# Attention phase: the per-block max split moves to GpSimd, the lifted rows go through an SBUF staging row, and the V copies and residual add are re-timed

A Trainium2 kernel in raw Bass, reviewed for correctness before it was run.

## The reference

~~~python
import numpy as np
import jax
import jax.numpy as jnp
def _softmax(x, axis=-1):
    return jax.nn.softmax(x, axis=axis)
def _gelu(x):
    return jax.nn.gelu(x, approximate=True)
def _silu(x):
    return jax.nn.silu(x)
def _sigmoid(x):
    return jax.nn.sigmoid(x)
def _layernorm(x, axis=-1, eps=1e-05):
    m = jnp.mean(x, axis=axis, keepdims=True)
    v = jnp.var(x, axis=axis, keepdims=True)
    return (x - m) / jnp.sqrt(v + eps)
def _scatter_add(tgt, idx, src, axis=0):
    return tgt.at[idx].add(src)
def _segment_sum(src, seg, n):
    return jax.ops.segment_sum(src, seg, n)
kernel_name = 'mk_hybrid_d1_jaxref_r4_156df9'
def setup_inputs(seed: int=0):
    np.random.seed(seed)
    _w = jnp.asarray
    def _L0_attn_a_setup():
        import jax, jax.numpy as jnp
        import numpy as np
        B, S, E, H = (4, 512, 256, 16)
        DH = E // H
        key = jax.random.key(seed)
        kx, kq, kk, kv = jax.random.split(key, 4)
        scale = 1.0 / np.sqrt(E)
        x = jax.random.normal(kx, (B, S, E), dtype=jnp.float32)
        Wq = jax.random.uniform(kq, (H, E, DH), dtype=jnp.float32, minval=-scale, maxval=scale)
        Wk = jax.random.uniform(kk, (H, E, DH), dtype=jnp.float32, minval=-scale, maxval=scale)
        Wv = jax.random.uniform(kv, (H, E, DH), dtype=jnp.float32, minval=-scale, maxval=scale)
        return {'x': x, 'Wq': Wq, 'Wk': Wk, 'Wv': Wv}
    _L0_attn_a_in = _L0_attn_a_setup()
    def _L0_attn_b_setup():
        import jax, jax.numpy as jnp
        import numpy as np
        B, S, D = (4, 512, 256)
        EXPAND = 2
        D_INNER = EXPAND * D
        D_CONV = 4
        N_EXPERTS = 8
        TOP_K = 2
        ROUTER_HIDDEN = 128
        def _simple_ssm(h, in_w, cw, cb, out_w):
            zx = jnp.einsum('bsd,ed->bse', h, in_w)
            z, x = jnp.split(zx, 2, axis=-1)
            xc = jnp.transpose(x, (0, 2, 1))
            xc = jax.lax.conv_general_dilated(xc, cw, window_strides=(1,), padding=((D_CONV - 1, 0),), feature_group_count=D_INNER, dimension_numbers=('NCH', 'OIH', 'NCH'))
            xc = xc + cb[None, :, None]
            x = jnp.transpose(xc, (0, 2, 1))
            x = jax.nn.silu(x) * jax.nn.silu(z)
            return jnp.einsum('bse,de->bsd', x, out_w)
        def _forward(hidden_states, in_proj_w, conv_w, conv_b, out_proj_w, router_w1, router_w2):
            rh = jax.nn.silu(jnp.einsum('bsd,hd->bsh', hidden_states, router_w1))
            logits = jnp.einsum('bsh,eh->bse', rh, router_w2)
            probs = jax.nn.softmax(logits, axis=-1)
            rw, sel = jax.lax.top_k(probs, TOP_K)
            rw = rw / jnp.sum(rw, axis=-1, keepdims=True)
            comb = jnp.sum(jax.nn.one_hot(sel, N_EXPERTS, dtype=rw.dtype) * rw[..., None], axis=2)
            expert_outs = jax.vmap(_simple_ssm, in_axes=(None, 0, 0, 0, 0))(hidden_states, in_proj_w, conv_w, conv_b, out_proj_w)
            return jnp.einsum('ebsd,bse->bsd', expert_outs, comb)
        key = jax.random.key(seed)
        ks = jax.random.split(key, 8)
        s = lambda fan_in: 1.0 / np.sqrt(fan_in)
        hidden_states = jax.random.normal(ks[0], (B, S, D), dtype=jnp.float32)
        in_proj_w = jax.random.uniform(ks[1], (N_EXPERTS, 2 * D_INNER, D), minval=-s(D), maxval=s(D), dtype=jnp.float32)
        conv_w = jax.random.uniform(ks[2], (N_EXPERTS, D_INNER, 1, D_CONV), minval=-s(D_CONV), maxval=s(D_CONV), dtype=jnp.float32)
        conv_b = jax.random.uniform(ks[3], (N_EXPERTS, D_INNER), minval=-s(D_CONV), maxval=s(D_CONV), dtype=jnp.float32)
        out_proj_w = jax.random.uniform(ks[4], (N_EXPERTS, D, D_INNER), minval=-s(D_INNER), maxval=s(D_INNER), dtype=jnp.float32)
        router_w1 = jax.random.uniform(ks[5], (ROUTER_HIDDEN, D), minval=-s(D), maxval=s(D), dtype=jnp.float32)
        router_w2 = jax.random.uniform(ks[6], (N_EXPERTS, ROUTER_HIDDEN), minval=-s(ROUTER_HIDDEN), maxval=s(ROUTER_HIDDEN), dtype=jnp.float32)
        return {'hidden_states': hidden_states, 'in_proj_w': in_proj_w, 'conv_w': conv_w, 'conv_b': conv_b, 'out_proj_w': out_proj_w, 'router_w1': router_w1, 'router_w2': router_w2}
    _L0_attn_b_in = _L0_attn_b_setup()
    def _L0_ffn_setup():
        import jax, jax.numpy as jnp
        import numpy as np
        EPS = 1e-05
        @jax.custom_vjp
        def ste_quantize(w):
            scale = jnp.maximum(jnp.mean(jnp.abs(w)), EPS)
            return jnp.clip(jnp.round(w / scale), -1.0, 1.0)
        def _ste_fwd(w):
            return (ste_quantize(w), None)
        def _ste_bwd(_, g):
            return (g,)
        ste_quantize.defvjp(_ste_fwd, _ste_bwd)
        key = jax.random.key(seed)
        k1, k2 = jax.random.split(key)
        x = jax.random.normal(k1, (8, 2048, 256), dtype=jnp.float32)
        weight = jax.random.normal(k2, (256, 256), dtype=jnp.float32) * 0.02
        return {'x': x, 'weight': weight}
    _L0_ffn_in = _L0_ffn_setup()
    _d = {'L0_attn_a_x': _L0_attn_a_in['x'], 'L0_attn_a_Wq': _L0_attn_a_in['Wq'], 'L0_attn_a_Wk': _L0_attn_a_in['Wk'], 'L0_attn_a_Wv': _L0_attn_a_in['Wv'], 'L0_attn_b_in_proj_w': _L0_attn_b_in['in_proj_w'], 'L0_attn_b_conv_w': _L0_attn_b_in['conv_w'], 'L0_attn_b_conv_b': _L0_attn_b_in['conv_b'], 'L0_attn_b_out_proj_w': _L0_attn_b_in['out_proj_w'], 'L0_attn_b_router_w1': _L0_attn_b_in['router_w1'], 'L0_attn_b_router_w2': _L0_attn_b_in['router_w2'], 'L0_ffn_weight': _L0_ffn_in['weight']}
    _x0 = _d['L0_attn_a_x']
    _d['L0_attn_a_x'] = jax.random.normal(jax.random.fold_in(jax.random.key(seed), 1), (2, 2048, 256), dtype=_x0.dtype)
    del _x0
    return _d
def reference(L0_attn_a_x, L0_attn_a_Wq, L0_attn_a_Wk, L0_attn_a_Wv, L0_attn_b_in_proj_w, L0_attn_b_conv_w, L0_attn_b_conv_b, L0_attn_b_out_proj_w, L0_attn_b_router_w1, L0_attn_b_router_w2, L0_ffn_weight):
    def _L0_attn_a_ref(x, Wq, Wk, Wv):
        import jax, jax.numpy as jnp
        import numpy as np
        B, S, E, H = (4, 512, 256, 16)
        DH = E // H
        b, s, e = x.shape
        h, _, dh = Wq.shape
        q = jnp.einsum('bse,hed->bhsd', x, Wq)
        k = jnp.einsum('bse,hed->bhsd', x, Wk)
        v = jnp.einsum('bse,hed->bhsd', x, Wv)
        scores = jnp.einsum('bhsd,bhtd->bhst', q, k) / jnp.sqrt(jnp.asarray(dh, x.dtype))
        causal = jnp.tril(jnp.ones((s, s), dtype=bool))
        scores = jnp.where(causal, scores, jnp.asarray(-jnp.inf, x.dtype))
        attn = jax.nn.softmax(scores, axis=-1)
        out = jnp.einsum('bhst,bhtd->bhsd', attn, v)
        return out.transpose(0, 2, 1, 3).reshape(b, s, h * dh)
    def _L0_attn_b_ref(hidden_states, in_proj_w, conv_w, conv_b, out_proj_w, router_w1, router_w2):
        import jax, jax.numpy as jnp
        import numpy as np
        B, S, D = (4, 512, 256)
        EXPAND = 2
        D_INNER = EXPAND * D
        D_CONV = 4
        N_EXPERTS = 8
        TOP_K = 2
        ROUTER_HIDDEN = 128
        def _simple_ssm(h, in_w, cw, cb, out_w):
            zx = jnp.einsum('bsd,ed->bse', h, in_w)
            z, x = jnp.split(zx, 2, axis=-1)
            xc = jnp.transpose(x, (0, 2, 1))
            xc = jax.lax.conv_general_dilated(xc, cw, window_strides=(1,), padding=((D_CONV - 1, 0),), feature_group_count=D_INNER, dimension_numbers=('NCH', 'OIH', 'NCH'))
            xc = xc + cb[None, :, None]
            x = jnp.transpose(xc, (0, 2, 1))
            x = jax.nn.silu(x) * jax.nn.silu(z)
            return jnp.einsum('bse,de->bsd', x, out_w)
        def _forward(hidden_states, in_proj_w, conv_w, conv_b, out_proj_w, router_w1, router_w2):
            rh = jax.nn.silu(jnp.einsum('bsd,hd->bsh', hidden_states, router_w1))
            logits = jnp.einsum('bsh,eh->bse', rh, router_w2)
            probs = jax.nn.softmax(logits, axis=-1)
            rw, sel = jax.lax.top_k(probs, TOP_K)
            rw = rw / jnp.sum(rw, axis=-1, keepdims=True)
            comb = jnp.sum(jax.nn.one_hot(sel, N_EXPERTS, dtype=rw.dtype) * rw[..., None], axis=2)
            expert_outs = jax.vmap(_simple_ssm, in_axes=(None, 0, 0, 0, 0))(hidden_states, in_proj_w, conv_w, conv_b, out_proj_w)
            return jnp.einsum('ebsd,bse->bsd', expert_outs, comb)
        return _forward(hidden_states, in_proj_w, conv_w, conv_b, out_proj_w, router_w1, router_w2)
    def _L0_ffn_ref(x, weight):
        import jax, jax.numpy as jnp
        import numpy as np
        EPS = 1e-05
        @jax.custom_vjp
        def ste_quantize(w):
            scale = jnp.maximum(jnp.mean(jnp.abs(w)), EPS)
            return jnp.clip(jnp.round(w / scale), -1.0, 1.0)
        def _ste_fwd(w):
            return (ste_quantize(w), None)
        def _ste_bwd(_, g):
            return (g,)
        ste_quantize.defvjp(_ste_fwd, _ste_bwd)
        w_ternary = ste_quantize(weight)
        scale = jnp.maximum(jnp.mean(jnp.abs(weight)), EPS)
        return jnp.einsum('bsi,oi->bso', x, w_ternary * scale)
    x = L0_attn_a_x
    x = x + _L0_attn_a_ref(_layernorm(x, axis=-1), L0_attn_a_Wq, L0_attn_a_Wk, L0_attn_a_Wv)
    x = x + _L0_ffn_ref(_layernorm(x, axis=-1), L0_ffn_weight)
    x = x + _L0_attn_b_ref(_layernorm(x, axis=-1), L0_attn_b_in_proj_w, L0_attn_b_conv_w, L0_attn_b_conv_b, L0_attn_b_out_proj_w, L0_attn_b_router_w1, L0_attn_b_router_w2)
    x = x + _L0_ffn_ref(_layernorm(x, axis=-1), L0_ffn_weight)
    return x
_drawn_inputs = setup_inputs
def setup_inputs(seed=0):
    import zlib
    import numpy as np
    out = dict(_drawn_inputs(seed))
    spreads = {}
    factors = {'L0_attn_a_Wq': 3.489, 'L0_attn_a_Wk': 3.42, 'L0_attn_b_conv_b': 2.915}
    for name, (base, spread) in spreads.items():
        noise = np.random.default_rng([zlib.crc32(name.encode()), seed]).standard_normal(out[name].shape)
        drawn = base * np.exp(spread * noise) if base else spread * noise
        out[name] = jnp.asarray(drawn.astype(out[name].dtype))
    for name, factor in factors.items():
        out[name] = (out[name] * factor).astype(out[name].dtype)
    return out
~~~

## The kernel before

This version passed the check below.

Parts that the change does not touch are left out, as marked.

~~~python
from contextlib import ExitStack
import numpy as np
import concourse.bass as bass
from concourse import mybir
F32 = mybir.dt.float32
F32R = mybir.dt.float32r
BF16 = mybir.dt.bfloat16
ALU = mybir.AluOpType
ACT = mybir.ActivationFunctionType
AX = mybir.AxisListType
P = 128
BATCH, SEQ, EMB = 2, 2048, 256
TOK = BATCH * SEQ
TILES = TOK // P
SBLK = TOK // 512
KC = EMB // P
HEADS, DH = 16, 16
GRP = 4
NGRP = HEADS // GRP
QBLK = SEQ // 512
KTILES = SEQ // P
EXPERTS, INNER, TAPS, RH = 8, 512, 4, 128
CCH = INNER // P
EPS = 1e-5
SCORE_SCALE = float(DH) ** -0.5
NEG = -1e30
SPLIT_Q = (0, 0, 0, 1, 1, 2)
SPLIT_K = (0, 1, 2, 0, 1, 0)
QK_ROWS = DH * len(SPLIT_Q)
MAX_ROWS = 3 * GRP
S_ROWS = QK_ROWS + MAX_ROWS
def steps(eng, n):
    yield 0
    with eng.Fori(1, n) as i:
        yield i
def first(i):
    return isinstance(i, int) and i == 0
class Chain:
    def __init__(self, eng, sem, base=0):
        self.eng, self.sem, self.base, self.n = eng, sem, base, 0
    def __call__(self, ins):
        ins.then_inc(self.sem, 1)
        self.n += 1
        self.eng.wait_ge(self.sem, self.base + self.n)
def pipeline(eng, step):
    with eng.Fori(0, SBLK // 2 - 2) as h:
        for j in range(2):
            step(h * 2 + j, j, 3)
    for i in range(SBLK - 4, SBLK):
        step(i, i % 2, SBLK - 1 - i)
class Norm:
    def __init__(self, env, name, sb, ps, used=None, per=1, outputs=None):
        sem = env["sem"]
        self.used, self.per = used, per
# ... lines 55 to 59 left out
        self.xn = sb("xn", [P, 2, 4, EMB])
        if outputs is None:
            self.xt_hi = sb("xt_hi", [P, 2, KC, 512], F32R)
            self.xt_lo = sb("xt_lo", [P, 2, KC, 512], F32R)
# ... lines 64 to 68 left out
    def hi(self, i, j):
        return self.xt_hi[:, j] if self.outputs is None else self.outputs[0][:, :, bass.ds(i * 512, 512)]
    def lo(self, i, j):
        return self.xt_lo[:, j] if self.outputs is None else self.outputs[1][:, :, bass.ds(i * 512, 512)]
    def constants(self, pool):
        for buf, value in ((self.eps, EPS), (self.nhalf, -0.5), (self.threehalf, 1.5), (self.power, -0.5)):
            pool.memset(buf[:], value).then_inc(self.set_s, 1)
        pool.wait_ge(self.set_s, 4)
    def root_of(self, pool, i, j):
        link = Chain(pool, self.root_chain_s, i * 6)
        y, sq, sc = self.root[:, j], self.sq[:, j], self.scaled[:, j]
        pool.wait_ge(self.var_ready_s, i + 1)
# ... lines 81 to 85 left out
        link(pool.tensor_tensor(sq, sq, self.threehalf[:], ALU.add))
        pool.tensor_tensor(self.rstd[:, j], y, sq, ALU.mult).then_inc(self.root_done_s, 1)
    def norm(self, dve, i, j):
        link = Chain(dve, self.var_chain_s, i * 6)
# ... lines 90 to 109 left out
    def begin(self, dve, ready):
# ... lines 111 to 117 left out
        self.low(dve, 0, 0)
    def turn(self, pe, i, j):
        pe.wait_ge(self.normed_s, i + 1)
        pe.wait_ge(self.low_done_s, i + 1)
# ... lines 122 to 143 left out
def phase_project(nc, env, consts, x, wq_t, wk_t, wv_t, wf_t, qk_parts):
    with ExitStack() as ctx:
        def sb(name, shape, dt=F32):
            return ctx.enter_context(nc.sbuf_tensor("pj_" + name, shape, dt))
        def ps(name, shape):
            return ctx.enter_context(nc.psum_tensor("pj_" + name, shape, F32))
# ... lines 150 to 169 left out
        with nc.Block() as block:
# ... lines 171 to 232 left out
            def _(dve):
                dve.sem_inc(rest_done, 4)
                def ready(i):
                    dve.wait_ge(loaded_x[i], 16 if i < 2 else 16 * (SBLK - 2))
                    if i == 2:
                        dve.wait_ge(w_hi_done, 1)
                        dve.tensor_tensor(w_lo[:], w_raw[:], w_hi[:].bitcast(F32), ALU.subtract).then_inc(w_lo_done, 1)
                norm.begin(dve, ready)
                def step(i, p, left):
# ... lines 242 to 245 left out
                    for j in range(4):
                        dve.wait_ge(first_done, i * 4 + j + 1)
                        dve.wait_ge(low_done, i * 4 + j + 1)
                        dve.tensor_tensor(rest[:, j], ps_p[:, j], part[:, p, j, 0], ALU.subtract).then_inc(rest_done, 1)
                        if j == 1 and left > 2:
                            norm.norm(dve, i + 3, 1 - p)
# ... lines 252 to 264 left out
            def _(pe):
                pe.sem_inc(norm.transposed_s, 2)
                pe.sem_inc(norm.low_done_s, 1)
                pe.sem_inc(projected, 12)
                pe.wait_ge(loaded_c, env["const_dmas"] * 16)
                norm.turn(pe, 0, 0)
                pe.wait_ge(w_lo_done, 1)
                def step(i, p, left):
                    if left > 0:
                        norm.turn(pe, i + 1, 1 - p)
                    norm.wait_parts(pe, i)
                    hi, lo = norm.xt_hi[:, p], norm.xt_lo[:, p]
# ... lines 277 to 298 left out
                pe.wait_ge(norm.low_done_s, SBLK + 1)
                pe.wait_ge(f_summed, 1)
                pe.matmul(norm.ps_t[:, 0, 0:1], env["ones"][:], abcopy[:], start=True, stop=True).then_inc(f_total, 1)
LEAD = 18
def attention_blocks():
    return [(b, q) for b in range(BATCH) for q in range(QBLK)]
def max_stream():
    out = []
    for b, q in attention_blocks():
        block = [("max", b, q, qt, pair, ch) for qt in range(4) for pair in range(GRP // 2) for ch in range(q + 1)]
        out += [(step, step is block[-1]) for step in block]
    return out
def with_lifts(steps_of_max, pending=None):
    out, wait = [], 0
    for step, last in steps_of_max:
        out.append(step)
        if pending:
            wait += 1
            if wait == 2:
                out.append(("lift",) + pending)
                pending = None
        if last:
            out.append(("negate",) + step[1:3])
            pending, wait = step[1:3], 0
    assert pending is None
    return out
def attention_prologue():
    return with_lifts(max_stream()[:2 * LEAD])
def attention_order():
    stream = max_stream()
    stream = with_lifts(stream[2 * LEAD:] + stream[:2 * LEAD])
    ahead = []
    for step in stream:
        if step[0] == "max" and (not ahead or sum(e[0] == "max" for e in ahead[-1]) == 2):
            ahead.append([])
        ahead[-1].append(step)
    tiles = [(b, q, u) for b, q in attention_blocks() for u in range(4 * (q + 1))]
    order = []
    for x, (b, q, u) in enumerate(tiles):
        mine = ahead[x]
        cut = 1
        order += [("score", b, q, u, 0), ("score", b, q, u, 1)] + mine[:cut]
        if x:
            order.append(("value",) + tiles[x - 1])
        order += [("score", b, q, u, 2), ("score", b, q, u, 3)]
        if x and tiles[x - 1][:2] != tiles[x][:2]:
            order.append(("copy",) + tiles[x - 1][:2])
        if x > 1 and tiles[x - 2][:2] != tiles[x - 1][:2]:
            order.append(("turn",) + tiles[x - 2][:2])
        order += mine[cut:]
    order += [("value",) + tiles[-1], ("copy",) + tiles[-1][:2], ("turn",) + tiles[-1][:2]]
    return order
def phase_attention(nc, env, qk_parts, max_rows):
    with ExitStack() as ctx:
        def sb(name, shape, dt=F32):
            return ctx.enter_context(nc.sbuf_tensor("at_" + name, shape, dt))
        sem = env["sem"]
        ident, identb, mask_q, mask_k = env["ident"], env["identb"], env["mask_q"], env["mask_k"]
        res, v_all = env["res"], env["v_all"]
        env["k"].append(sb("k1", [S_ROWS, GRP, SEQ], BF16))
        env["q"].append(sb("q1", [S_ROWS, GRP, SEQ], BF16))
        kb, qb = env["k"], env["q"]
        vb = [sb(f"v{b}", [P, KTILES, GRP, 32]) for b in range(BATCH)]
        probs = sb("probs", [P, 2, GRP, 512])
        o_t = sb("o_t", [P, 512])
        mx = sb("mx", [P, 4, GRP, QBLK])
        nm = sb("nm", [P, 4, GRP])
        nm_r = sb("nm_r", [P, 4, GRP])
        nm3 = sb("nm3", [P, 4, 3, GRP], BF16)
        rden = sb("rden", [P, 4, GRP])
        gain = sb("gain", [P, 4, GRP, DH])
        S_BANKS = 3
        ps_s = ctx.enter_context(nc.psum_tensor("at_ps_s", [P, S_BANKS, 512], F32))
        ps_m = ctx.enter_context(nc.psum_tensor("at_ps_m", [P, 2, 2, 512], F32))
        ps_o = ctx.enter_context(nc.psum_tensor("at_ps_o", [P, 512], F32))
        prologue, order = attention_prologue(), attention_order()
        kinds = [o[0] for o in order]
        n_score, n_value, n_block = kinds.count("score"), kinds.count("value"), BATCH * QBLK
        SLOT_KINDS = ("max", "lift", "turn")
        n_pro = sum(o[0] in SLOT_KINDS for o in prologue)
        pro_lifts = sum(o[0] == "lift" for o in prologue)
        n_slot = sum(k in SLOT_KINDS for k in kinds)
        assert n_pro % 2 == 0 and n_slot % 2 == 0 and n_score % GRP == 0 and n_value % 2 == 0
        qk_loaded = env["qk_loaded"]
        v_copied = [sem(f"at_v_copied{b}") for b in range(BATCH)]
        rows_set, v_ones = sem("at_rows_set"), sem("at_v_ones")
        scored, exped, valued = sem("at_scored"), sem("at_exped"), sem("at_valued")
        slot_made, slot_read = sem("at_slot_made"), sem("at_slot_read")
        nm_ready, lift_chain = sem("at_nm_ready"), sem("at_lift_chain")
        o_copied, turn_chain = sem("at_o_copied"), sem("at_turn_chain")
        QK_DMAS = 2 * len(SPLIT_Q)
        slot_b = [ps_m[:, k, 0, 0:256].bitcast(BF16) for k in range(2)]
        def tiles_through(b, q):
            blocks = attention_blocks()
            return sum(4 * (x[1] + 1) for x in blocks[:blocks.index((b, q)) + 1])
        def item_end(b, g):
            return g * n_value - (BATCH - 1 - b) * (n_value // BATCH)
        with nc.Block() as block:
            @block.sync
            def _(sp):
                for j in range(2):
                    sp.wait_ge(env["stored"][j], (SBLK // 2 + 1) * 64)
                load_qk(sp, env, qk_parts, 1, 0)
                for b in range(BATCH):
                    sp.dma_start(kb[b][QK_ROWS:S_ROWS], max_rows).then_inc(rows_set, 16)
                with sp.Fori(1, NGRP) as g:
                    for b in range(BATCH):
                        sp.wait_ge(valued, item_end(b, g))
                        load_qk(sp, env, qk_parts, b, g)
                sp.wait_ge(valued, item_end(0, NGRP))
                load_qk(sp, env, qk_parts, 0, 0)
                sp.wait_ge(qk_loaded[0], (NGRP + 1) * QK_DMAS * 16)
            @block.gpsimd
            def _(pool):
                for b in range(BATCH):
                    pool.memset(vb[b][:, :, :, DH:], 1.0).then_inc(v_ones, 1)
                for g in steps(pool, NGRP):
                    for b in range(BATCH):
                        if not first(g):
                            pool.wait_ge(valued, item_end(b, g))
                        for t in range(KTILES):
                            ins = pool.tensor_copy(vb[b][:, t, :, 0:DH], v_all[:, b * KTILES + t, bass.ts(g, GRP), :])
                        ins.then_inc(v_copied[b], 1)
            @block.tensor
            def _(pe):
                def max_step(step, slot, g, ahead):
                    _, b, q, qt, pair, ch = step
                    if (qt, pair, ch) == (0, 0, 0) and q == 0:
                        pe.wait_ge(qk_loaded[b], (g + 1 + ahead) * QK_DMAS * 16)
                    diag = ch == q
                    width = (qt + 1) * P if diag else 512
                    rows = q * 512 + qt * P
                    for i in range(2):
                        h = 2 * pair + i
                        ins = pe.matmul(ps_m[:, slot, i, 0:width], qb[b][0:QK_ROWS, h, rows:rows + P],
                                        kb[b][0:QK_ROWS, h, ch * 512:ch * 512 + width], start=True, stop=not diag)
                        if diag:
                            ins = pe.matmul(ps_m[:, slot, i, width - P:width], identb[:], mask_q[:],
                                            start=False, stop=True)
                    ins.then_inc(slot_made, 1)
                def lift(slot, n):
                    pe.wait_ge(nm_ready, n + 1)
                    for qt in range(4):
                        ins = pe.transpose(slot_b[slot][QK_ROWS:S_ROWS, qt * P:(qt + 1) * P],
                                           nm3[:, qt].rearrange("p a h -> p (a h)"), identb[:])
                    ins.then_inc(slot_made, 1)
                pe.sem_inc(exped, 2)
                k = n_lift = 0
                for step in prologue:
                    if step[0] in SLOT_KINDS and k >= 2:
                        pe.wait_ge(slot_read, k - 1)
                    if step[0] == "max":
                        max_step(step, k % 2, 0, 0)
                    elif step[0] == "lift":
                        lift(k % 2, n_lift)
                        n_lift += 1
                    k += step[0] in SLOT_KINDS
                pe.wait_ge(rows_set, BATCH * 16)
                with pe.Fori(0, NGRP) as g:
                    s = k = v = n_lift = n_turn = 0
                    for step in order:
                        kind, b, q = step[:3]
                        if kind in SLOT_KINDS:
                            pe.wait_ge(slot_read, g * n_slot + n_pro + k - 1)
                        if kind == "score":
                            u, h = step[3:]
                            pe.wait_ge(exped, g * n_score + max(s, min(s + 1, 2)))
                            j = max(u - 4 * q, 0)
                            diag = u >= 4 * q
                            width = 512 - j * P
                            q0 = q * 512 + j * P
                            ins = pe.matmul(ps_s[:, s % S_BANKS, 0:width], kb[b][0:S_ROWS, h, u * P:(u + 1) * P],
                                            qb[b][0:S_ROWS, h, q0:q0 + width], start=True, stop=not diag)
                            if diag:
                                ins = pe.matmul(ps_s[:, s % S_BANKS, 0:P], identb[:], mask_k[:], start=False, stop=True)
                            ins.then_inc(scored, 1)
                            s += 1
                        elif kind == "max":
                            max_step(step, k % 2, g, 1 if b == 0 else 0)
                        elif kind == "value":
                            u = step[3]
                            if u == 0 and q == 0:
                                pe.wait_ge(v_copied[b], g + 1)
                                pe.wait_ge(v_ones, BATCH)
                            if u == 0 and (b or q):
                                pe.wait_ge(o_copied, g * n_block + b * QBLK + q)
                            pe.wait_ge(exped, g * n_score + GRP * (v + 1) + 2)
                            j = max(u - 4 * q, 0)
                            for h in range(GRP):
                                ins = pe.matmul(ps_o[32 * h:32 * h + 32, j * P:512], vb[b][:, u, h, :],
                                                probs[:, v % 2, h, 0:512 - j * P],
                                                start=(u == 0), stop=(u == 4 * q + 3))
                            ins.then_inc(valued, 1)
                            v += 1
                        elif kind == "lift":
                            lift(k % 2, g * n_block + pro_lifts + n_lift)
                            n_lift += 1
                        elif kind == "turn":
                            pe.wait_ge(o_copied, g * n_block + n_turn + 1)
                            for qt in range(4):
                                ins = pe.transpose(ps_m[:, k % 2, 0, qt * P:(qt + 1) * P],
                                                   o_t[:, qt * P:(qt + 1) * P], ident[:])
                            ins.then_inc(slot_made, 1)
                            n_turn += 1
                        k += kind in SLOT_KINDS
            @block.scalar
            def _(act):
                with act.Fori(0, NGRP) as g:
                    s = n = k = 0
                    turn_slot = 0
                    for step in order:
                        kind, b, q = step[:3]
                        if kind == "score":
                            u, h = step[3:]
                            act.wait_ge(scored, g * n_score + s + 1)
                            unit = s // GRP
                            if unit >= 2 and h == 0:
                                act.wait_ge(valued, g * n_value + unit - 1)
                            width = 512 - max(u - 4 * q, 0) * P
                            act.activation(probs[:, unit % 2, h, 0:width], ps_s[:, s % S_BANKS, 0:width], ACT.Exp,
                                           scale=SCORE_SCALE).then_inc(exped, 1)
                            s += 1
                        elif kind == "copy":
                            act.wait_ge(valued, g * n_value + tiles_through(b, q))
                            if n:
                                act.wait_ge(slot_made, g * n_slot + n_pro + turn_slot)
                            act.activation(o_t[:], ps_o[:], ACT.Copy).then_inc(o_copied, 1)
                            n += 1
                        k += kind in SLOT_KINDS
                        if kind == "turn":
                            turn_slot = k
            @block.vector
            def _(dve):
                def max_step(step, slot, made):
                    _, b, q, qt, pair, ch = step
                    dve.wait_ge(slot_made, made + 1)
                    width = (qt + 1) * P if ch == q else 512
                    dve.tensor_reduce(mx[:, qt, 2 * pair:2 * pair + 2, ch], ps_m[:, slot, :, 0:width],
                                      AX.X, ALU.max).then_inc(slot_read, 1)
                def negate(q, n, made):
                    link = Chain(dve, lift_chain, n * 4)
                    dve.wait_ge(slot_read, made)
                    link(dve.tensor_reduce(nm[:], mx[:, :, :, 0:q + 1], AX.X, ALU.max, negate=True))
                    link(dve.tensor_copy(nm3[:, :, 0], nm[:]))
                    link(dve.tensor_tensor(nm_r[:], nm[:], nm3[:, :, 0], ALU.subtract))
                    link(dve.tensor_copy(nm3[:, :, 1], nm_r[:]))
                    dve.tensor_tensor(nm3[:, :, 2], nm_r[:], nm3[:, :, 1], ALU.subtract).then_inc(nm_ready, 1)
                def place(b, q, slot, made):
                    dve.wait_ge(slot_made, made + 1)
                    for h in range(GRP):
                        ins = dve.tensor_copy(qb[b][QK_ROWS:S_ROWS, h, q * 512:(q + 1) * 512],
                                              slot_b[slot][QK_ROWS:S_ROWS, :])
                    ins.then_inc(slot_read, 1)
                k = n = 0
                for step in prologue:
                    kind, b, q = step[:3]
                    if kind == "max":
                        max_step(step, k % 2, k)
                    elif kind == "negate":
                        negate(q, n, k)
                        n += 1
                    elif kind == "lift":
                        place(b, q, k % 2, k)
                    k += kind in SLOT_KINDS
                with dve.Fori(0, NGRP) as g:
                    k = n_lift = n_turn = 0
                    for step in order:
                        kind, b, q = step[:3]
                        made = g * n_slot + n_pro + k
                        if kind == "max":
                            max_step(step, k % 2, made)
                        elif kind == "negate":
                            negate(q, g * n_block + pro_lifts + n_lift, made)
                            n_lift += 1
                        elif kind == "lift":
                            place(b, q, k % 2, made)
                        elif kind == "turn":
                            dve.wait_ge(slot_made, made + 1)
                            link = Chain(dve, turn_chain, (g * n_block + n_turn) * 2)
                            o = ps_m[:, k % 2, 0].rearrange("p (t h d) -> p t h d", t=4, h=GRP)
                            link(dve.reciprocal(rden[:], o[:, :, :, DH]))
                            link(dve.tensor_tensor(gain[:], o[:, :, :, 0:DH],
                                                   rden[:].unsqueeze(3).to_broadcast([P, 4, GRP, DH]), ALU.mult))
                            tile0 = b * KTILES + q * 4
                            r = res[:, tile0:tile0 + 4, bass.ts(g, GRP * DH)]
                            dve.tensor_tensor(r, r, gain[:].rearrange("p t h d -> p t (h d)"), ALU.add)\
                                .then_inc(slot_read, 1)
                            n_turn += 1
                        k += kind in SLOT_KINDS
def transposed_block(res, s):
    return res[:, bass.ts(s, 4), :].rearrange("p t d -> p (t d)").rearrange("p (c q) -> p c q", c=KC)
def phase_ffn(nc, env, name, untranspose, out=None):
    with ExitStack() as ctx:
        def sb(n, shape, dt=F32):
            return ctx.enter_context(nc.sbuf_tensor(f"{name}_{n}", shape, dt))
        def ps(n, shape):
            return ctx.enter_context(nc.psum_tensor(f"{name}_{n}", shape, F32))
        def sem(n):
            return env["sem"](f"{name}_{n}")
        ident, res, w_tern, scale = env["ident"], env["res"], env["w_tern"], env["scale"]
        ps_f = ps("ps_f", [P, 4, EMB])
        ps_a = ps("ps_a", [P, 2, 4, EMB])
        made, added = sem("made"), sem("added")
        turned, joined, stored = sem("turned"), sem("joined"), sem("stored")
        norm = Norm(env, name + "_n", sb, ps, made)
        with nc.Block() as block:
            @block.sync
            def _(sp):
                if out is not None:
                    ov = out.rearrange("b (n p) d -> p (b n) d", p=P)
                    with sp.Fori(0, SBLK) as s:
                        sp.wait_ge(added, s + 1 + 1)
                        sp.dma_start(ov[:, bass.ts(s, 4), :], res[:, bass.ts(s, 4), :]).then_inc(stored, 16)
                    sp.wait_ge(stored, SBLK * 16)
            @block.scalar
# ... lines 614 to 633 left out
            def _(dve):
# ... lines 635 to 641 left out
                def step(i, p, left):
# ... lines 643 to 646 left out
                    if left > 0:
                        norm.low(dve, i + 1, 1 - p)
                    dve.wait_ge(made, i + 1 + 2)
                    r = res[:, bass.ds(i * 4, 4), :]
                    dve.scalar_tensor_tensor(out=r, in0=ps_f[:], scalar=scale[:, 0:1], in1=r,
                                             op0=ALU.mult, op1=ALU.add).then_inc(added, 1)
                pipeline(dve, step)
            @block.tensor
            def _(pe):
# ... lines 656 to 668 left out
                def step(i, p, left):
                    if left > 0:
                        norm.turn(pe, i + 1, 1 - p)
                    norm.wait_parts(pe, i)
                    pe.wait_ge(added, i + 1)
                    for t in range(4):
                        n = 0
                        for c in range(KC):
                            for a in (norm.xt_hi, norm.xt_lo):
                                ins = pe.matmul(ps_f[:, t], a[:, p, c, t * P:(t + 1) * P], w_tern[:, c],
                                                start=(n == 0), stop=(n == 2 * KC - 1))
                                n += 1
                    ins.then_inc(made, 1)
                pipeline(pe, step)
WIN, WOUT = KC * 2 * INNER, CCH * EMB
PIECES = SBLK - 2
PIECE = (WIN + WOUT) // PIECES
def load_weights(sp, env, win_t, wout_t, e):
    w_raw = env["w_raw"]
    sp.dma_start(w_raw[:, 0:WIN].rearrange("p (c n) -> p c n", c=KC),
                 win_t[bass.ds(e, 1)].rearrange("a (c p) n -> p (a c) n", p=P)).then_inc(env["w_loaded"], 16)
    sp.dma_start(w_raw[:, WIN:].rearrange("p (c n) -> p c n", c=CCH),
                 wout_t[bass.ds(e, 1)].rearrange("a (c p) n -> p (a c) n", p=P)).then_inc(env["w_loaded"], 16)
def phase_router(nc, env, w1_t, w2_t, win_t, wout_t):
    with ExitStack() as ctx:
        def sb(n, shape, dt=F32):
            return ctx.enter_context(nc.sbuf_tensor("rt_" + n, shape, dt))
        def ps(n, shape):
            return ctx.enter_context(nc.psum_tensor("rt_" + n, shape, F32))
# ... lines 698 to 725 left out
        with nc.Block() as block:
# ... lines 727 to 732 left out
            def _(pool):
                pool.iota(idx[:], pattern=[[0, TILES], [1, EXPERTS]], base=0, channel_multiplier=0,
                          allow_small_or_imprecise_dtypes=True).then_inc(idx_done, 1)
                norm.constants(pool)
                for i in range(3):
# ... lines 738 to 774 left out
            def _(dve):
# ... lines 776 to 802 left out
                link(dve.tensor_reduce(m1[:], lg[:], AX.X, ALU.max))
                dve.tensor_tensor(cand[:], lg[:], wide(m1), ALU.subtract).then_inc(shifted, 1)
                dve.wait_ge(shifted, 1)
                pick(pick1, m1)
# ... lines 807 to 813 left out
                link(dve.reciprocal(m2[:], m1[:]))
                dve.tensor_tensor(ex[:], ex[:], wide(m2), ALU.mult).then_inc(comb_done, 1)
                dve.wait_ge(comb_turned, 1)
                dve.tensor_copy(comb_tt[:], ps_c[:]).then_inc(comb_copied, 1)
# ... lines 818 to 855 left out
def phase_mixture(nc, env, win_t, conv_w, conv_b, wout_t, comb_t, keep_hist):
    with ExitStack() as ctx:
        def sb(n, shape, dt=F32):
            return ctx.enter_context(nc.sbuf_tensor("mx_" + n, shape, dt))
        def ps(n, shape):
            return ctx.enter_context(nc.psum_tensor("mx_" + n, shape, F32))
# ... lines 862 to 864 left out
        HIST = TAPS - 1
        ACT_BUFS = 4
# ... lines 867 to 880 left out
        def w_in(buf, par, c, col):
            at = c * 2 * INNER + col
            return buf[:, par, at:at + P]
        def w_out(buf, par, ch, half):
            at = WIN + ch * EMB + half * P
            return buf[:, par, at:at + P]
# ... lines 887 to 893 left out
        CH_E = SBLK * CCH
        def walk(eng):
            yield 0, 0, 0, 0, 0, None
            with eng.Fori(0, EXPERTS // 2) as pair:
# ... lines 898 to 906 left out
        with nc.Block() as block:
            @block.sync
            def _(sp):
# ... lines 910 to 917 left out
                sp.wait_ge(comb_stored, 32)
                def refill(e, last):
                    sp.wait_ge(w_lo_done, (e + 1) * PIECES)
                    load_weights(sp, env, win_t, wout_t, e if last else e + 1)
                def load_comb(e, s, j):
                    sp.wait_ge(weighted, e * SBLK + s + 1)
                    src = comb_t[bass.ds(s * 4, 4), bass.ds(e, 1), :].rearrange("a e t -> e a t")
                    sp.dma_start(comb[:, j].rearrange("p (a t) -> p a t", a=4), src.to_broadcast([P, 4, P]))\
                      .then_inc(comb_loaded[j], 16)
                def turn(pair, last):
                    for par in range(2):
                        e = pair * 2 + par
# ... lines 930 to 943 left out
            def _(pe):
                pe.sem_inc(o_made, ACT_BUFS)
                def gated_in(par, e, s, j, n, c):
# ... lines 947 to 950 left out
                    for out, made, freed, col in ((ps_x, x_made, x_copied, INNER), (ps_z, z_made, gated, 0)):
                        pe.wait_ge(freed, k + 1)
                        i = 0
                        for kc in range(KC):
                            hi, lo = (w_in(w, par, kc, col + c * P) for w in (w_hi, w_lo))
                            for a, b in ((hi, ht_hi), (hi, ht_lo), (lo, ht_hi)):
                                ins = pe.matmul(out[:, c % 2], a, b[:, kc, tok], start=(i == 0), stop=(i == 3 * KC - 1))
                                i += 1
                        ins.then_inc(made, 1)
                def project_out(par, j, n, c):
                    k = n * CCH + c
# ... lines 962 to 980 left out
            def _(act):
# ... lines 982 to 994 left out
                for par, e, s, j, n, prev in walk(act):
# ... lines 996 to 998 left out
                    for c in range(CCH):
# ... lines 1000 to 1010 left out
                        if c == 1 and not isinstance(s, int):
                            at = bass.ds(s * PIECE - 2 * PIECE, PIECE)
                            act.activation(w_hi[:, 1 - par, at], w_raw[:, at], ACT.Copy).then_inc(w_hi_done, 1)
                        if c > 1:
                            cut(n, c - 2)
# ... lines 1016 to 1018 left out
            def _(dve):
# ... lines 1020 to 1026 left out
                def convolve(e, s, j, n, c):
# ... lines 1028 to 1034 left out
                    bias = cb[:, bass.ds(e, 1), c:c + 1].rearrange("p a c -> p (a c)")
                    dve.tensor_scalar(out, xin[:, c, 0:512], w(0), bias, ALU.mult, ALU.add).then_inc(tap, 1)
                    for i in range(1, TAPS):
                        dve.wait_ge(tap, k * TAPS + i)
                        dve.scalar_tensor_tensor(out=out, in0=xin[:, c, i:i + 512], scalar=w(i), in1=out,
                                                 op0=ALU.mult, op1=ALU.add).then_inc(tap, 1)
                    dve.tensor_scalar(xin[:, c, 0:HIST], xin[:, c, 512:512 + HIST], keep[:, bass.ds(s, 1)], None,
                                      ALU.mult).then_inc(hist_done, 1)
                def multiply(n, c):
                    k = n * CCH + c
                    dve.wait_ge(silu_done, k + 1 + 2)
                    dve.wait_ge(gated, k + 1 + 2)
                    dve.tensor_tensor(act_x[:, c % 2], act_x[:, c % 2], gate[:, c % 2], ALU.mult).then_inc(mul_done, 1)
                def weigh(j, n):
                    dve.wait_ge(o_made, (n + 1) * CCH + ACT_BUFS)
                    dve.wait_ge(added, n + 1)
                    dve.tensor_tensor(part[:], ps_o[:, j], comb[:, j].unsqueeze(1).to_broadcast([P, KC, 512]),
                                      ALU.mult).then_inc(weighted, 1)
                for par, e, s, j, n, prev in walk(dve):
                    for c in range(CCH):
# ... lines 1055 to 1063 left out
            def _(pool):
# ... lines 1065 to 1071 left out
                def accumulate(s, n):
                    pool.wait_ge(weighted, n + 1 + 2)
                    r = res[:, bass.ds(s * 4, 4), :].rearrange("p t d -> p (t d)")
                    pool.tensor_tensor(r, r, part[:].rearrange("p c q -> p (c q)"), ALU.add).then_inc(added, 1)
                for par, e, s, j, n, prev in walk(pool):
                    for c in range(CCH):
# ... lines 1078 to 1081 left out
                        if c == 2 and not isinstance(s, int):
                            at = bass.ds(s * PIECE - 2 * PIECE, PIECE)
                            pool.wait_ge(w_hi_done, (e + 1) * PIECES + s - 1)
                            pool.tensor_tensor(w_lo[:, 1 - par, at], w_raw[:, at], w_hi[:, 1 - par, at].bitcast(F32),
                                               ALU.subtract).then_inc(w_lo_done, 1)
                    if prev is not None:
                        if isinstance(s, int) and s == 0:
# ... lines 1089 to 1091 left out
def transformer(nc, x, wq_t, wk_t, wv_t, win_t, conv_w, conv_b, wout_t, w1_t, w2_t, wf_t,
                identity, identity_b, mask_q, mask_k, max_rows, ones, keep_hist, out):
    qk_parts = nc.dram_tensor("qk_parts", [2, 3, EMB, TOK], BF16, kind="Internal").ap()
    comb_t = nc.dram_tensor("comb_t", [TILES, EXPERTS, P], F32, kind="Internal").ap()
    with ExitStack() as ctx:
        def keep(name, shape, dt=F32):
            return ctx.enter_context(nc.sbuf_tensor("sb_" + name, shape, dt))
        env = {"sem": lambda name: ctx.enter_context(nc.semaphore(name))}
# ... lines 1100 to 1106 left out
        with ExitStack() as attention:
            env["v_all"] = attention.enter_context(nc.sbuf_tensor("v_all", [P, TILES, HEADS, DH], F32))
            for name in ("k", "q"):
                env[name] = [attention.enter_context(nc.sbuf_tensor(f"at_{name}0", [S_ROWS, GRP, SEQ], BF16))]
# ... lines 1111 to 1115 left out
        with ExitStack() as mixture:
            def for_mixture(name, shape, dt=F32):
                return mixture.enter_context(nc.sbuf_tensor(name, shape, dt))
# ... lines 1119 to 1127 left out
def kernel(L0_attn_a_x, L0_attn_a_Wq, L0_attn_a_Wk, L0_attn_a_Wv, L0_attn_b_in_proj_w, L0_attn_b_conv_w,
# ... lines 1129 to 1156 left out
    args = {n: nc.dram_tensor(n, a.shape, mybir.dt.from_np(a.dtype), kind="ExternalInput").ap() for n, a in arrays.items()}
    out = nc.dram_tensor("out", (BATCH, SEQ, EMB), F32, kind="ExternalOutput").ap()
# ... lines 1159 to 1161 left out
~~~

## The change

The change takes work off VectorE in the attention phase. GpSimd cuts the negated row maxima into three bf16 parts. VectorE frees the PSUM slot after one small copy into `lift_row` and later broadcasts that row to all four heads with a single copy. The residual add is deferred behind the slot release, `mx` is double-buffered by block parity, and the V tiles for the other batch are copied a few at a time during the value steps.

~~~diff
--- before.py
+++ after.py
@@ -28,14 +28,8 @@
 SPLIT_K = (0, 1, 2, 0, 1, 0)
 QK_ROWS = DH * len(SPLIT_Q)
 MAX_ROWS = 3 * GRP
 S_ROWS = QK_ROWS + MAX_ROWS
-def steps(eng, n):
-    yield 0
-    with eng.Fori(1, n) as i:
-        yield i
-def first(i):
-    return isinstance(i, int) and i == 0
 class Chain:
     def __init__(self, eng, sem, base=0):
         self.eng, self.sem, self.base, self.n = eng, sem, base, 0
     def __call__(self, ins):
@@ -307,18 +301,21 @@
     for b, q in attention_blocks():
         block = [("max", b, q, qt, pair, ch) for qt in range(4) for pair in range(GRP // 2) for ch in range(q + 1)]
         out += [(step, step is block[-1]) for step in block]
     return out
-def with_lifts(steps_of_max, pending=None):
-    out, wait = [], 0
-    for step, last in steps_of_max:
+def with_lifts(stream):
+    out, pending, wait = [], None, 0
+    for step, last in stream:
         out.append(step)
         if pending:
             wait += 1
             if wait == 2:
                 out.append(("lift",) + pending)
+            elif wait == 3:
+                out.append(("place",) + pending)
                 pending = None
         if last:
+            assert pending is None
             out.append(("negate",) + step[1:3])
             pending, wait = step[1:3], 0
     assert pending is None
     return out
@@ -342,12 +339,15 @@
             order.append(("value",) + tiles[x - 1])
         order += [("score", b, q, u, 2), ("score", b, q, u, 3)]
         if x and tiles[x - 1][:2] != tiles[x][:2]:
             order.append(("copy",) + tiles[x - 1][:2])
-        if x > 1 and tiles[x - 2][:2] != tiles[x - 1][:2]:
+        turn = x > 1 and tiles[x - 2][:2] != tiles[x - 1][:2]
+        if turn:
             order.append(("turn",) + tiles[x - 2][:2])
         order += mine[cut:]
-    order += [("value",) + tiles[-1], ("copy",) + tiles[-1][:2], ("turn",) + tiles[-1][:2]]
+        if turn:
+            order.append(("add",) + tiles[x - 2][:2])
+    order += [("value",) + tiles[-1], ("copy",) + tiles[-1][:2], ("turn",) + tiles[-1][:2], ("add",) + tiles[-1][:2]]
     return order
 def phase_attention(nc, env, qk_parts, max_rows):
     with ExitStack() as ctx:
         def sb(name, shape, dt=F32):
@@ -360,12 +360,14 @@
         kb, qb = env["k"], env["q"]
         vb = [sb(f"v{b}", [P, KTILES, GRP, 32]) for b in range(BATCH)]
         probs = sb("probs", [P, 2, GRP, 512])
         o_t = sb("o_t", [P, 512])
-        mx = sb("mx", [P, 4, GRP, QBLK])
+        mx = sb("mx", [P, 2, 4, GRP, QBLK])
         nm = sb("nm", [P, 4, GRP])
         nm_r = sb("nm_r", [P, 4, GRP])
         nm3 = sb("nm3", [P, 4, 3, GRP], BF16)
+        zero = sb("zero", [P, 4, GRP])
+        lift_row = sb("lift_row", [P, 512], BF16)
         rden = sb("rden", [P, 4, GRP])
         gain = sb("gain", [P, 4, GRP, DH])
         S_BANKS = 3
         ps_s = ctx.enter_context(nc.psum_tensor("at_ps_s", [P, S_BANKS, 512], F32))
@@ -383,10 +385,10 @@
         v_copied = [sem(f"at_v_copied{b}") for b in range(BATCH)]
         rows_set, v_ones = sem("at_rows_set"), sem("at_v_ones")
         scored, exped, valued = sem("at_scored"), sem("at_exped"), sem("at_valued")
         slot_made, slot_read = sem("at_slot_made"), sem("at_slot_read")
-        nm_ready, lift_chain = sem("at_nm_ready"), sem("at_lift_chain")
-        o_copied, turn_chain = sem("at_o_copied"), sem("at_turn_chain")
+        negated, nm_ready, lift_chain, placed = sem("at_negated"), sem("at_nm_ready"), sem("at_lift_chain"), sem("at_placed")
+        o_copied, added, turn_chain = sem("at_o_copied"), sem("at_added"), sem("at_turn_chain")
         QK_DMAS = 2 * len(SPLIT_Q)
         slot_b = [ps_m[:, k, 0, 0:256].bitcast(BF16) for k in range(2)]
         def tiles_through(b, q):
             blocks = attention_blocks()
@@ -411,15 +413,42 @@
             @block.gpsimd
             def _(pool):
                 for b in range(BATCH):
                     pool.memset(vb[b][:, :, :, DH:], 1.0).then_inc(v_ones, 1)
-                for g in steps(pool, NGRP):
-                    for b in range(BATCH):
-                        if not first(g):
-                            pool.wait_ge(valued, item_end(b, g))
-                        for t in range(KTILES):
-                            ins = pool.tensor_copy(vb[b][:, t, :, 0:DH], v_all[:, b * KTILES + t, bass.ts(g, GRP), :])
-                        ins.then_inc(v_copied[b], 1)
+                pool.memset(zero[:], 0.0).then_inc(v_ones, 1)
+                pool.wait_ge(v_ones, BATCH + 1)
+                v_flat = v_all[:].rearrange("p t h d -> p (t h d)")
+                def copy_v(b, g, t):
+                    at = bass.ds(g * (GRP * DH) + (b * KTILES + t) * HEADS * DH, GRP * DH)
+                    return pool.tensor_copy(vb[b][:, t, :, 0:DH], v_flat[:, at].rearrange("p (h d) -> p h d", h=GRP))
+                def cut_max(n):
+                    link = Chain(pool, lift_chain, n * 3)
+                    pool.wait_ge(negated, n + 1)
+                    link(pool.tensor_tensor(nm3[:, :, 0], nm[:], zero[:], ALU.add))
+                    link(pool.tensor_tensor(nm_r[:], nm[:], nm3[:, :, 0], ALU.subtract))
+                    link(pool.tensor_tensor(nm3[:, :, 1], nm_r[:], zero[:], ALU.add))
+                    pool.tensor_tensor(nm3[:, :, 2], nm_r[:], nm3[:, :, 1], ALU.subtract).then_inc(nm_ready, 1)
+                for n in range(pro_lifts):
+                    cut_max(n)
+                for t in range(KTILES):
+                    ins = copy_v(0, 0, t)
+                ins.then_inc(v_copied[0], 1)
+                with pool.Fori(0, NGRP) as g:
+                    n_lift = v = 0
+                    for step in order:
+                        kind, b, q = step[:3]
+                        if kind == "negate":
+                            cut_max(g * n_block + pro_lifts + n_lift)
+                            n_lift += 1
+                        elif kind == "value":
+                            t, odd = divmod(v % (n_value // BATCH), 2)
+                            if t < KTILES and odd:
+                                if t == 0:
+                                    pool.wait_ge(valued, g * n_value + v)
+                                ins = copy_v(1 - b, g + b, t)
+                                if t == KTILES - 1:
+                                    ins.then_inc(v_copied[1 - b], 1)
+                            v += 1
             @block.tensor
             def _(pe):
                 def max_step(step, slot, g, ahead):
                     _, b, q, qt, pair, ch = step
@@ -461,8 +490,10 @@
                         if kind in SLOT_KINDS:
                             pe.wait_ge(slot_read, g * n_slot + n_pro + k - 1)
                         if kind == "score":
                             u, h = step[3:]
+                            if u == 0 and h == 0:
+                                pe.wait_ge(placed, g * n_block + b * QBLK + q + 2)
                             pe.wait_ge(exped, g * n_score + max(s, min(s + 1, 2)))
                             j = max(u - 4 * q, 0)
                             diag = u >= 4 * q
                             width = 512 - j * P
@@ -478,9 +509,9 @@
                         elif kind == "value":
                             u = step[3]
                             if u == 0 and q == 0:
                                 pe.wait_ge(v_copied[b], g + 1)
-                                pe.wait_ge(v_ones, BATCH)
+                                pe.wait_ge(v_ones, BATCH + 1)
                             if u == 0 and (b or q):
                                 pe.wait_ge(o_copied, g * n_block + b * QBLK + q)
                             pe.wait_ge(exped, g * n_score + GRP * (v + 1) + 2)
                             j = max(u - 4 * q, 0)
@@ -532,59 +563,68 @@
                 def max_step(step, slot, made):
                     _, b, q, qt, pair, ch = step
                     dve.wait_ge(slot_made, made + 1)
                     width = (qt + 1) * P if ch == q else 512
-                    dve.tensor_reduce(mx[:, qt, 2 * pair:2 * pair + 2, ch], ps_m[:, slot, :, 0:width],
+                    dve.tensor_reduce(mx[:, q % 2, qt, 2 * pair:2 * pair + 2, ch], ps_m[:, slot, :, 0:width],
                                       AX.X, ALU.max).then_inc(slot_read, 1)
-                def negate(q, n, made):
-                    link = Chain(dve, lift_chain, n * 4)
+                def negate(q, made):
                     dve.wait_ge(slot_read, made)
-                    link(dve.tensor_reduce(nm[:], mx[:, :, :, 0:q + 1], AX.X, ALU.max, negate=True))
-                    link(dve.tensor_copy(nm3[:, :, 0], nm[:]))
-                    link(dve.tensor_tensor(nm_r[:], nm[:], nm3[:, :, 0], ALU.subtract))
-                    link(dve.tensor_copy(nm3[:, :, 1], nm_r[:]))
-                    dve.tensor_tensor(nm3[:, :, 2], nm_r[:], nm3[:, :, 1], ALU.subtract).then_inc(nm_ready, 1)
-                def place(b, q, slot, made):
+                    dve.tensor_reduce(nm[:], mx[:, q % 2, :, :, 0:q + 1], AX.X, ALU.max, negate=True)\
+                       .then_inc(negated, 1)
+                def fetch(slot, n, made):
                     dve.wait_ge(slot_made, made + 1)
-                    for h in range(GRP):
-                        ins = dve.tensor_copy(qb[b][QK_ROWS:S_ROWS, h, q * 512:(q + 1) * 512],
-                                              slot_b[slot][QK_ROWS:S_ROWS, :])
-                    ins.then_inc(slot_read, 1)
-                k = n = 0
+                    dve.wait_ge(placed, n + 1)
+                    dve.tensor_copy(lift_row[QK_ROWS:S_ROWS, :], slot_b[slot][QK_ROWS:S_ROWS, :]).then_inc(slot_read, 1)
+                def place(b, q, made):
+                    dve.wait_ge(slot_read, made)
+                    dve.tensor_copy(qb[b][QK_ROWS:S_ROWS, :, q * 512:(q + 1) * 512],
+                                    lift_row[QK_ROWS:S_ROWS, :].unsqueeze(1).to_broadcast([MAX_ROWS, GRP, 512]))\
+                       .then_inc(placed, 1)
+                dve.sem_inc(placed, 1)
+                k = n = through = 0
                 for step in prologue:
                     kind, b, q = step[:3]
                     if kind == "max":
                         max_step(step, k % 2, k)
                     elif kind == "negate":
-                        negate(q, n, k)
+                        negate(q, k)
+                    elif kind == "lift":
+                        fetch(k % 2, n, k)
                         n += 1
-                    elif kind == "lift":
-                        place(b, q, k % 2, k)
+                        through = k + 1
+                    elif kind == "place":
+                        place(b, q, through)
                     k += kind in SLOT_KINDS
                 with dve.Fori(0, NGRP) as g:
-                    k = n_lift = n_turn = 0
+                    k = n_lift = n_turn = through = 0
                     for step in order:
                         kind, b, q = step[:3]
                         made = g * n_slot + n_pro + k
+                        tile0 = b * KTILES + q * 4
                         if kind == "max":
                             max_step(step, k % 2, made)
                         elif kind == "negate":
-                            negate(q, g * n_block + pro_lifts + n_lift, made)
+                            negate(q, made)
+                        elif kind == "lift":
+                            fetch(k % 2, g * n_block + pro_lifts + n_lift, made)
                             n_lift += 1
-                        elif kind == "lift":
-                            place(b, q, k % 2, made)
+                            through = k + 1
+                        elif kind == "place":
+                            place(b, q, g * n_slot + n_pro + through)
                         elif kind == "turn":
                             dve.wait_ge(slot_made, made + 1)
-                            link = Chain(dve, turn_chain, (g * n_block + n_turn) * 2)
+                            link = Chain(dve, turn_chain, g * n_block + n_turn)
                             o = ps_m[:, k % 2, 0].rearrange("p (t h d) -> p t h d", t=4, h=GRP)
                             link(dve.reciprocal(rden[:], o[:, :, :, DH]))
-                            link(dve.tensor_tensor(gain[:], o[:, :, :, 0:DH],
-                                                   rden[:].unsqueeze(3).to_broadcast([P, 4, GRP, DH]), ALU.mult))
-                            tile0 = b * KTILES + q * 4
+                            dve.tensor_tensor(gain[:], o[:, :, :, 0:DH],
+                                              rden[:].unsqueeze(3).to_broadcast([P, 4, GRP, DH]), ALU.mult)\
+                               .then_inc(slot_read, 1)
+                            through = k + 1
+                            n_turn += 1
+                        elif kind == "add":
+                            dve.wait_ge(slot_read, g * n_slot + n_pro + through)
                             r = res[:, tile0:tile0 + 4, bass.ts(g, GRP * DH)]
-                            dve.tensor_tensor(r, r, gain[:].rearrange("p t h d -> p t (h d)"), ALU.add)\
-                                .then_inc(slot_read, 1)
-                            n_turn += 1
+                            dve.tensor_tensor(r, r, gain[:].rearrange("p t h d -> p t (h d)"), ALU.add).then_inc(added, 1)
                         k += kind in SLOT_KINDS
 def transposed_block(res, s):
     return res[:, bass.ts(s, 4), :].rearrange("p t d -> p (t d)").rearrange("p (c q) -> p c q", c=KC)
 def phase_ffn(nc, env, name, untranspose, out=None):
~~~

## The check

The check is the build for the chip, then a run in the instruction-level simulator with its race detector on. The run must end, and the outputs must be finite and agree with the reference within bounds. The ways it can end:

A. it passes
B. a data race: two accesses to the same memory (SBUF, PSUM or DRAM) that nothing orders, a PSUM bank conflict among them
C. a semaphore race: a wait that different increments can meet, or an increment or clear that is not ordered with a wait and can change what the wait sees
D. deadlock or hang: instructions wait on each other for ever, whether the build finds the cycle, the simulator stops, or the run times out
E. NaN or inf turns up in an output or on the way
F. wrong values: finite, but they differ from the reference by more than the check allows
G. a read of memory that was never written or still holds another tile's data, or an access out of bounds
H. the build refuses the kernel: no space, an operand or instruction that the hardware rules do not allow, or a check of the builder such as low-precision accumulation
I. the chip stops the program with an error

## The review, before the run

**Schedule counts.** A group has 80 tiles, 160 max steps, 8 lifts and 8 turns, so `n_slot` is 176. The prologue has 36 max steps and 2 lifts, so `n_pro` is 38. Both are even, and "place" and "add" are outside `SLOT_KINDS`, so all engines count the same `k`. The shortest block has 8 max steps, so `assert pending is None` holds. "place" lands after the first max of the chunk following the lift, so there are still 80 chunks and each starts with a max.

**`placed`.** It starts at 1 through `dve.sem_inc(placed, 1)`.
- Fetch n waits for `n + 1`, which means place n-1 has read `lift_row`.
- The first score of block N waits for N + 2, which is exactly place N.
- The tightest cases are block (0,3), placed in chunk 23 and scored at tile 24, and (1,3), placed in chunk 63 and scored at tile 64. Both places precede the score in `order`, so PE does not wait on its own later work.
- Group g ends with 8(g+1)+2 places done, enough for both leading blocks of the next group.

**`lift_row`.** Place waits on `slot_read` at `through`, the fetch's own increment. A later max may also have incremented, but VectorE completes in order, and PE's old `k - 1` waits already relied on that. A turn between lift and place would only raise `through`.

**`qb` max rows.** Place rewrites rows 96–107 after a fetch that waited for a PE lift issued later than the previous group's scores. Loads touch only rows 0–95. The one-instruction write has a head stride. Its elements are disjoint from the current block's columns, although a coarse interval test would see overlap.

**`mx`, `nm`, `nm_r`, `nm3`.** Consecutive blocks alternate q parity, including 3 to 0. Negate waits for every earlier `slot_read`. The next negate follows a fetch, which follows the lift, which waited `nm_ready`. That protects `nm`, `nm_r` and `nm3` from overwrite and orders the old `mx` read before its buffer is reused. `lift_chain` takes three links per cut with base `n * 3`, which matches.

**Turn and add.** Reciprocal to gain is ordered by `turn_chain`, now one link with base `g * n_block + n_turn`. Gain to add is ordered by `slot_read`. Nobody waits on `added`. The next overwrite of `gain` follows later max steps whose `slot_read` PE waited for before the next turn, so the add is ordered by in-order completion. Even turns at tiles 41 and 45 have such max steps between them. The last add is left to the block end, as before.

**V copies.**
- At v=1 the pool waits for `g*80+1`, which covers group g-1's reads of `vb[1]`.
- At v=41 it waits for `g*80+41`, which covers batch 0's reads of `vb[0]`.
- Tile 15 is copied at v%40 = 31, before PE needs `v_copied`. `v_copied[0]` starts at 1 and gains one per group; `v_copied[1]` reaches g+1 in group g.
- In the last group `copy_v(0, 4, t)` reads wrong but written data, ending at 256+3840+64 = 4160 of 8192, and nobody uses it. The batch 1 maximum ends exactly at 8192.

**Deadlock.** Each new wait on PE, VectorE or GpSimd depends on work earlier in `order`. The two prologue cuts precede the initial V copy, but PE needs no V during the prologue.

**PSUM.** The layout is unchanged at eight banks, and PE refills a slot's two banks only after its reader has incremented `slot_read`. GpSimd touches only SBUF, as the Trainium skill's PSUM page requires.

**Build and numerics.** The extra SBUF is about 1.3 KiB per partition, against roughly 165 KiB of large visible buffers. The mixed fp32/bf16 subtracts were already accepted on VectorE. Adding `zero` only performs the rounding, and `zero` is awaited with `v_ones` at 3. `steps` and `first` have no other visible use.

**Least trust.** The least certain place is the strided four-head place beside running scores, together with the unwaited `added`. Both close under exact access patterns and in-order completion.

A 0.85, B 0.05, C 0.02, D 0.02, E 0.005, F 0.02, G 0.01, H 0.02, I 0.005

Forecast: A

## The result

The version passed the check.

## Why

The pass fits the code: each wait that the change removed has a replacement, and the new counts agree on every engine. Only this one run is shown, so the slips below are "not run".

**Score against place.** The slot release moved from the copies into `qb` to the copy into `lift_row`, so `slot_read` no longer says that the rows of `qb` are written. `pe.wait_ge(placed, g * n_block + b * QBLK + q + 2)` replaces that order. `placed` is seeded with 1, and block number 4b+q of group g makes it 8g + 4b + q + 2. With `+ 1`, a score could start while its own block's place was outstanding (not run).

The place must also come before that score in `order`. Counting the max steps of `order` from 0, those of block (0,3) are numbers 12 to 43. The lift follows number 45 and the place follows number 46, in chunk 23, and the first score is at tile 24. The margin is one tile.

**`lift_row`.** Fetch n waits for `placed` at n + 1, so the earlier place has finished reading. The place waits for `slot_read` at `through`, the fetch's own count. In this `order` no turn or lift falls between a lift and its place; a turn there would raise `through`, but VectorE would already have issued that work, so no cycle would form.

**`mx` and the split.** The old negate waited on `lift_chain` after its reduction, which held back the next block's maxes. The new one only increments `negated`. The dimension indexed by `q % 2` lets the next block write elsewhere. When a half is used again, a fetch has waited for the lift, the lift for `nm_ready`, and GpSimd for `negated`. That chain also protects `nm` and `nm3`. With a single `mx`, the next block's first max would overwrite data that the negate reads, with no wait on the negate between them (not run).

**V tiles.** At v = 1 the pool waits for 80g + 1 and at v = 41 for 80g + 41, so the old readers of the target `vb` have finished. The last copy is at v = 31 or 71, and its increment of `v_copied` stands earlier in the schedule than PE's wait for that batch. In the last group `copy_v(0, 4, t)` stays inside `v_flat`: its end is 4160 of 8192. The old form, `bass.ts(g, GRP)` on the 16 heads, would name heads 16 to 19 at g = 4 (not run).

**Turn and add.** The multiply that makes `gain` increments `slot_read`, and the add waits for that count. The next turn writes `gain` only after `link(dve.reciprocal(...))` has waited. That reciprocal follows the add in VectorE's order, so the unwaited `added` leaves no gap as long as VectorE completes in order.

**Numerics.** Adding `zero` and storing to bf16 gives the same kind of cut as the old copy. The residual is taken against the stored part, so `nm3` still sums closely to the negated maximum. `zero` is covered by `pool.wait_ge(v_ones, BATCH + 1)`.

The run does not settle which of these orders is the only one the race detector needed. It shows no speed.

## On a chip

The pass covers the build and the simulator alone; no chip run is shown. By the Trainium skill's GPSIMD Engine Reference, consecutive Pool instructions are no barrier between its cores: `cut_max` waits after each link and both it and the V copies stay within their partitions, so by the code that hazard does not arise. GpSimd's rounding to bf16 on the chip, and its port contention with VectorE, rest on nothing measured for this kernel.

## The review in hindsight

The review was right. The deciding step was counting `placed`: "The first score of block N waits for N + 2, which is exactly place N." It backed this with the tightest positions, chunk 23 against tile 24 and chunk 63 against tile 64. The count closes the race and the positions close the deadlock for the riskiest new semaphore.

It also followed the path from the reuse of `mx` back through the fetch, the lift and `nm_ready`, and it worked out the g = 4 V copy down to the end address 4160.

One step was longer than needed. For `gain` it went through later max steps and PE's waits. The next turn's own `link(dve.reciprocal(...))` waits for an instruction that follows the add on VectorE, which closes the reuse more directly. That would have lowered the doubt over the unwaited `added`. The result is the same.

## What to carry to other kernels

When a change frees a slot earlier by staging its data, the old release count no longer covers the final write: find each reader that relied on it and count the new semaphore, seed included, at the tightest block. When a chain moves to another engine, list the same-engine waits that go with it and check what now holds back the next writer of each source buffer. When copies run one loop trip ahead, work out the last trip's address.
